# A change to a kernel

A Trainium2 kernel in Tile for eight cores. Each change is traced through the code before it is run; then its result is given, and at the end why.

## The inputs

From the reference program:

~~~python
kernel_name = 'mk_xattn_ffn_d1_seqx_r8_deec02'
~~~

The reference program's inputs, by name, type and shape, before any split over the cores:

~~~text
x: bfloat16 [16, 64, 256]
ctx_512: bfloat16 [16, 64, 64]
L0_xattn_Wq: bfloat16 [2048, 256]
L0_xattn_w_kc_q: bfloat16 [16, 128, 192]
L0_xattn_w_kc_kv: bfloat16 [16, 128, 64]
L0_xattn_W_qr: bfloat16 [16, 192, 64]
L0_xattn_W_kr: bfloat16 [16, 64, 64]
L0_xattn_Wo: bfloat16 [256, 2048]
L0_ffn_router_w: bfloat16 [16, 256]
L0_ffn_expert_bias: bfloat16 [16]
L0_ffn_gate_proj: bfloat16 [16, 256, 224]
L0_ffn_up_proj: bfloat16 [16, 256, 224]
L0_ffn_down_proj: bfloat16 [16, 224, 256]
~~~

## The kernel

This version passes the check below.

~~~python
import numpy as np
from concourse import mybir
BF = mybir.dt.bfloat16
HF = mybir.dt.float16
F32 = mybir.dt.float32
ACT = mybir.ActivationFunctionType
ALU = mybir.AluOpType
AX = mybir.AxisListType
ENG = mybir.EngineType
CORES = ("core_a", "core_b", "hbm")
E, I, H = 16, 224, 256
def input_shard_spec():
    return {
        "x": (CORES, None, None),
        "ctx_512": (CORES, None, None),
        "L0_xattn_Wq": (CORES, None),
        "L0_xattn_w_kc_q": (CORES, None, None),
        "L0_xattn_w_kc_kv": (CORES, None, None),
        "L0_xattn_W_qr": (CORES, None, None),
        "L0_xattn_W_kr": (CORES, None, None),
        "L0_xattn_Wo": (None, CORES),
        "L0_ffn_gate_proj": (CORES, None, None),
        "L0_ffn_up_proj": (CORES, None, None),
    }
def _tables():
    inv = 1.0 / 10000.0 ** (np.arange(0, 64, 2, dtype=np.float32) / 64)
    f = np.arange(64, dtype=np.float32)[:, None] * inv[None, :]
    sin = np.repeat(np.sin(f), 2, axis=-1)
    cos = np.repeat(np.cos(f), 2, axis=-1)
    sin_signed = np.concatenate([-sin[:, :32], sin[:, 32:]], axis=1)
    rope = np.concatenate([cos, sin_signed], axis=1).astype(np.float32)
    rope = np.concatenate([rope, rope], axis=0)
    return rope
def kernel(tc, ins, outs):
    nc = tc.nc
    out = outs[0]
    rope_np = _tables()
    rope_d = nc.inline_tensor(rope_np, name="rope_tab")
    groups = [list(range(8))]
    def after(later, earlier, reason):
        tc.add_manual_dep(
            later.ins, earlier.ins.name,
            mybir.DependencyInfo(mybir.DependencyClass.Sync, mybir.DependencyReason.DATA), reason=reason,
        )
    from contextlib import ExitStack
    with ExitStack() as st:
        sb = st.enter_context(tc.tile_pool(name="sb", bufs=1))
        pp = st.enter_context(tc.psum_pool(name="pp", bufs=1))
        def ps(shape, dt, bank, name):
            return pp.tile(shape, dt, name=name, tag=f"bank{bank}")
        wq = sb.tile([128, 2, 256], BF, name="wq")
        wkcq = sb.tile([128, 2, 192], BF, name="wkcq")
        wqr = sb.tile([96, 2, 128], BF, name="wqr")
        wkr = sb.tile([64, 2, 64], BF, name="wkr")
        wkv = sb.tile([128, 2, 64], BF, name="wkv")
        wo = sb.tile([128, 2, 256], BF, name="wo")
        x_sb = sb.tile([128, 257], BF, name="x_sb")
        kv = sb.tile([128, 2, 64], BF, name="kv")
        rope = sb.tile([128, 128], F32, name="rope")
        ident_t = sb.tile([128, 128], BF, name="ident_t")
        rw = sb.tile([16, 256], BF, name="rw")
        bias = sb.tile([1, 16], BF, name="bias")
        lgu = [sb.tile([128, 2, 2, I], BF, name=n) for n in ("lgate", "lup")]
        gu_all = [[sb.tile([128, 2, 8 * I], BF, name=f"{n}{e}") for e in range(2)] for n in ("gate_all", "up_all")]
        down = [sb.tile([128, 7, 256], BF, name=f"down{g}") for g in range(4)]
        ones_bd = sb.tile([128, 2], HF, name="ones_bd")
        ident = ident_t[:]
        ident_h = sb.tile([128, 128], HF, name="ident_h")
        identh = ident_h[:]
        m_mine = [sb.tile([128, 128], HF, name=f"m_mine{j}") for j in range(2)]
        v_mine = sb.tile([128, 257], HF, name="v_mine")
        m_all = [sb.tile([128, 8, 128], HF, name=f"m_all{j}") for j in range(2)]
        v_all = sb.tile([128, 8, 257], HF, name="v_all")
        o_mine = sb.tile([128, 256], BF, name="o_mine")
        o_all = sb.tile([128, 8, 256], BF, name="o_all")
        eps = sb.tile([128, 1], F32, name="eps")
        ones_row = sb.tile([1, 128], BF, name="ones_row")
        bd = [sb.tile([128, 128], HF, name=f"bd{b}") for b in range(2)]
        junk = sb.tile([128, 512], BF, name="junk")
        cen = sb.tile([128, 2, 257], BF, name="cen")
        avg = sb.tile([128, 128], BF, name="avg")
        one = sb.tile([1, 1], F32, name="one")
        st.enter_context(tc.manual_schedule(engines={ENG.PE, ENG.Activation, ENG.DVE, ENG.SP}))
        gp, upj, dn = ins["L0_ffn_gate_proj"], ins["L0_ffn_up_proj"], ins["L0_ffn_down_proj"]
        nc.sync.dma_start(wq[:], ins["L0_xattn_Wq"].rearrange("(h k) c -> k h c", h=2))
        nc.scalar.dma_start(wkcq[:], ins["L0_xattn_w_kc_q"].rearrange("h k q -> k h q"))
        nc.sync.dma_start(wqr[:], ins["L0_xattn_W_qr"].rearrange("h (p j) r -> p h (j r)", j=2))
        nc.sync.dma_start(wkr[:], ins["L0_xattn_W_kr"].rearrange("h d r -> d h r"))
        nc.scalar.preload_act_table_set("natural_log_exp_and_others")
        dview = dn.rearrange("(r e) (ii b) h -> e r ii (b h)", e=2, b=7)
        def load_down(g, dep=None, ks=range(4)):
            for k in ks:
                ld = nc.sync.dma_start(
                    down[g][32 * k:32 * k + 32].rearrange("p b h -> p (b h)"), dview[g // 2, 4 * (g % 2) + k])
                if dep is not None:
                    after(ld, dep, "in order of use")
        nc.sync.dma_start(x_sb[:, 0:256], ins["x"].rearrange("b s c -> (b s) c"))
        def load_experts(w):
            nc.sync.dma_start(
                lgu[w][:].rearrange("p e j i -> p e (j i)"), (gp, upj)[w].rearrange("e (p j) i -> p e (j i)", j=2))
        load_down(0, None, (0, 1))
        load_experts(1)
        for hh in range(2):
            nc.sync.dma_start(kv[hh * 64:(hh + 1) * 64, :, :], ins["ctx_512"].rearrange("b l d -> l b d"))
        nc.sync.dma_start(rope[:], rope_d[:, :])
        nc.sync.dma_start(wo[:], ins["L0_xattn_Wo"].rearrange("(j p) k -> p j k", p=128))
        nc.sync.dma_start(wkv[:], ins["L0_xattn_w_kc_kv"].rearrange("h k d -> k h d"))
        load_experts(0)
        nc.gpsimd.memset(ident, 0.0)
        nc.gpsimd.affine_select(
            out=ident, in_=ident, compare_op=ALU.not_equal, fill=1.0, base=0, pattern=[[-1, 128]], channel_multiplier=1)
        nc.gpsimd.tensor_copy(identh, ident)
        nc.gpsimd.memset(ones_bd[:], 0.0)
        for hh in range(2):
            nc.gpsimd.memset(ones_bd[64 * hh:64 * hh + 64, hh:hh + 1], 1.0)
        nc.vector.memset(junk[:], 0.0)
        nc.vector.memset(eps[:], 1e-5)
        nc.vector.memset(ones_row[:], 0.5)
        nc.vector.memset(x_sb[:, 256:257], 0.0)
        nc.vector.memset(avg[:], 1.0 / 256)
        nc.vector.memset(one[:], 1.0)
        for b in range(2):
            nc.gpsimd.memset(bd[b][:], 0.0)
        nc.gpsimd.memset(cen[:], -1.0 / 256)
        for j in range(2):
            nc.gpsimd.affine_select(
                out=cen[:, j, 128 * j:128 * j + 128], in_=cen[:, j, 128 * j:128 * j + 128], compare_op=ALU.not_equal,
                fill=255.0 / 256, base=0, pattern=[[-1, 128]], channel_multiplier=1)
        nc.gpsimd.memset(cen[:, :, 256:257], 1.0 / 256)
        def warm(n, name, bank=7):
            jp = ps([128, 512], F32, bank, name)
            for _ in range(n):
                nc.tensor.matmul(jp[:], junk[:, 0:128], junk[:], start=True, stop=True)
        warm(6, "warm0")
        def ln_rstd(mv, rstd):
            nc.scalar.activation(rstd[:], mv[:, 1:2], ACT.Ln, bias=eps[:], scale=1.0)
            nc.scalar.activation(rstd[:], rstd[:], ACT.Exp, scale=-0.5)
        def ln_stats(src, name, defer=False):
            stats = sb.tile([128, 6], F32, name=name + "_st")
            mv = sb.tile([128, 2], F32, name=name + "_mv")
            nc.vector.bn_stats(stats[:], src)
            nc.vector.bn_aggr(mv[:], stats[:])
            rstd = sb.tile([128, 1], F32, name=name + "_rs")
            if not defer:
                ln_rstd(mv, rstd)
            return mv, rstd
        def ln_apply(src, mv, rstd, name):
            xh = sb.tile([128, 256], HF, name=name + "_xh")
            nc.vector.tensor_scalar(xh[:], src, mv[:, 0:1], rstd[:], op0=ALU.subtract, op1=ALU.mult)
            return xh
        pt_sb = sb.tile([96, 2, 2, 256], HF, name="pt_sb")
        wkcq_v = wkcq[:].rearrange("k h (p j) -> k h j p", j=2)
        pts = [ps([96, 2, 256], F32, 1 + h, f"pt{h}") for h in range(2)]
        def p_mm(h):
            for j in range(2):
                nc.tensor.matmul(pts[h][:, j, :], wkcq_v[:, h, j, :], wq[:, h, :], start=True, stop=True)
        p_mm(0)
        wT_p = ps([128, 4, 96], BF, 0, "wT_p")
        for h in range(2):
            nc.tensor.transpose(wT_p[:, h, :], wqr[:, h, :], ident[0:96, 0:96])
        for h in range(2):
            for j in range(2):
                nc.tensor.transpose(wT_p[64 * j:64 * j + 64, 2 + h, 0:64], wkr[:, h, :], ident[0:64, 0:64])
        p_mm(1)
        wT_sb = sb.tile([128, 4, 96], BF, name="wT_sb")
        nc.vector.tensor_copy(wT_sb[:, 0:2, :], wT_p[:, 0:2, :])
        nc.vector.tensor_copy(wT_sb[:, 2:4, 0:64], wT_p[:, 2:4, 0:64])
        nc.scalar.copy(pt_sb[:, 0], pts[0][:])
        nc.scalar.copy(pt_sb[:, 1], pts[1][:])
        a_ps = [ps([96, 2, 64], F32, bk, f"a_ps{bk}") for bk in (3, 6)]
        a_sb = sb.tile([96, 2, 2, 64], HF, name="a_sb")
        for j in range(2):
            sl = slice(64 * j, 64 * j + 64)
            for h in range(2):
                nc.tensor.matmul(a_ps[j][:, h, :], wT_sb[sl, h, :], wT_sb[sl, 2 + h, 0:64], start=True, stop=True)
        warm(1, "warm2")
        for j in range(2):
            nc.vector.tensor_copy(a_sb[:, j], a_ps[j][:])
        mv1, rstd1 = ln_stats(x_sb[:, 0:256], "ln1", defer=True)
        mp = [ps([128, 128], F32, bk, f"mp{bk}") for bk in (4, 7)]
        for jc in range(2):
            for h in range(2):
                for j in range(2):
                    nc.tensor.matmul(
                        mp[jc][:, 64 * h:64 * h + 64], pt_sb[:, h, j, 128 * jc:128 * jc + 128], a_sb[:, j, h, :],
                        start=(j == 0), stop=(j == 1))
        nc.scalar.copy(m_mine[0][:], mp[0][:])
        ln_rstd(mv1, rstd1)
        m_ready = nc.vector.tensor_copy(m_mine[1][:], mp[1][:])
        woT = [ps([128, 257], F32, bk, f"woT{bk}") for bk in (5, 3)]
        for h in range(2):
            for j in range(2):
                nc.tensor.matmul(woT[h][:], wo[:, j, 128 * h:128 * h + 128], cen[:, j, :], start=(j == 0), stop=(j == 1))
        warm(1, "warm3")
        xh1 = ln_apply(x_sb[:, 0:256], mv1, rstd1, "ln1")
        woT_sb = sb.tile([128, 2, 257], HF, name="woT_sb")
        for h in range(2):
            nc.scalar.copy(woT_sb[:, h], woT[h][:])
        xc = sb.tile([128, 256], HF, name="xc")
        xTp = ps([128, 2, 128], HF, 0, "xTp")
        for j in range(2):
            nc.tensor.transpose(xTp[:, j, :], xh1[:, 128 * j:128 * j + 128], identh)
        xT = sb.tile([128, 2, 128], HF, name="xT")
        nc.scalar.copy(xT[:], xTp[:])
        vp = ps([128, 257], F32, 6, "vp")
        for h in range(2):
            nc.tensor.matmul(vp[64 * h:64 * h + 64, :], wkv[:, h, :], woT_sb[:, h, :], start=True, stop=True)
        nc.scalar.copy(v_mine[:], vp[:])
        rc = sb.tile([128, 2, 64], F32, name="rc")
        rs = sb.tile([128, 2, 64], F32, name="rs")
        cosb = rope[:, 0:64].unsqueeze(1).broadcast_to([128, 2, 64])
        nc.vector.tensor_tensor(rc[:], kv[:], cosb, op=ALU.mult)
        for half in range(2):
            sinb = rope[:, 64 + 32 * half:96 + 32 * half].unsqueeze(1).broadcast_to([128, 2, 32])
            nc.vector.tensor_tensor(
                rs[:, :, 32 * half:32 * half + 32], kv[:, :, 32 - 32 * half:64 - 32 * half], sinb, op=ALU.mult
            )
        for b in range(2):
            for hh in range(2):
                sl = slice(64 * hh, 64 * hh + 64)
                nc.vector.tensor_tensor(bd[b][sl, sl], rc[sl, b, :], rs[sl, b, :], op=ALU.add)
        nc.vector.tensor_scalar(xc[:], x_sb[:, 0:256], mv1[:, 0:1], None, op0=ALU.subtract)
        bdT = sb.tile([128, 2, 128], HF, name="bdT")
        ga = [[t[:].rearrange("p j (r i) -> p j r i", r=8) for t in ts] for ts in gu_all]
        with tc.collective(
            replica_groups=groups, shared_outs=[m_all[0][:], m_all[1][:], v_all[:]] + [t[:] for ts in gu_all for t in ts], sems=7) as cc:
            n0 = [cc.remote_dma_broadcast_einops(
                m_all[j][:], m_mine[j][:], remote_sem=cc.sems[6 * j], repeat="R p f -> S p R f") for j in range(2)]
            n1 = cc.remote_dma_broadcast_einops(v_all[:], v_mine[:], remote_sem=cc.sems[1], repeat="R p f -> S p R f")
            ng = {}
            for e in range(2):
                for w in (1, 0):
                    ng[w, e] = sum(cc.remote_dma_broadcast_einops(
                        ga[w][e][:, j], lgu[w][:, e, j, :], remote_sem=cc.sems[2 + 2 * e + w], repeat="R p f -> S p R f")
                        for j in range(2))
            sent = cc.last_trigger
            for j in range(2):
                cc.wait_inc(cc.sems[6 * j], n0[j], acquire=[m_all[j][:]])
            cc.wait_inc(cc.sems[1], n1, acquire=[v_all[:]])
            for e in range(2):
                for w in range(2):
                    cc.wait_inc(cc.sems[2 + 2 * e + w], ng[w, e], acquire=[gu_all[w][e][:]])
        load_down(0, m_ready, (2, 3))
        for ld in (
            nc.sync.dma_start(rw[:], ins["L0_ffn_router_w"][:, :]),
            nc.sync.dma_start(bias[:], ins["L0_ffn_expert_bias"].rearrange("(o e) -> o e", o=1)),
        ):
            after(ld, m_ready, "exchange first")
        tT = sb.tile([128, 8, 128], HF, name="tT")
        stb, spb = [1, 2, 6, 7], [4, 5, 3, 0]
        tps = [ps([128, 2, 128], F32, stb[c], f"tp{c}") for c in range(4)]
        for j in range(2):
            for c in range(4):
                for k in range(2):
                    nc.tensor.matmul(
                        tps[c][:, k, :], m_all[j][:, 2 * c + k, :], xT[:, j, :], start=(j == 0 and k == 0), stop=(j == 1 and k == 1))
            if j == 0:
                bp = ps([128, 2, 128], HF, 3, "bp")
                for b in range(2):
                    nc.tensor.transpose(bp[:, b, :], bd[b][:], identh)
                nc.scalar.copy(bdT[:], bp[:])
        for c in range(4):
            if c % 2 == 0:
                nc.vector.tensor_copy(tT[:, 2 * c:2 * c + 2, :], tps[c][:])
            else:
                nc.scalar.copy(tT[:, 2 * c:2 * c + 2, :], tps[c][:])
        nmax = sb.tile([128, 16], HF, name="nmax")
        eT = sb.tile([128, 8, 128], HF, name="eT")
        rinv = sb.tile([128, 16], HF, name="rinv")
        cx = sb.tile([128, 8, 128], F32, name="cx")
        cT = sb.tile([128, 8, 128], HF, name="cT")
        sps, sts, smc = [None] * 4, [None] * 4, [None] * 4
        def pr(c):
            return slice(2 * c, 2 * c + 2)
        def score(c):
            sps[c] = ps([128, 2, 128], F32, spb[c], f"sp{c}")
            for k in range(2):
                for b in range(2):
                    nc.tensor.matmul(
                        sps[c][64 * b:64 * b + 64, k, :], tT[:, 2 * c + k, 64 * b:64 * b + 64], bdT[:, b, :], start=True, stop=True)
        def rowmax(c):
            nc.vector.tensor_reduce(
                nmax[:, 4 * c:4 * c + 4], sps[c][:].rearrange("p k (h l) -> p (k h) l", h=2), axis=AX.X, op=ALU.max, negate=True)
        def score_t(c):
            sts[c] = ps([128, 2, 128], F32, stb[c], f"sT{c}")
            for b in range(2):
                for h in range(2):
                    sl = slice(64 * h, 64 * h + 64)
                    nc.tensor.matmul(
                        sts[c][sl, :, 64 * b:64 * b + 64], bdT[:, b, sl], tT[:, pr(c), 64 * b:64 * b + 64],
                        start=(b == 0), stop=False)
        def expo(c):
            for k in range(2):
                for h in range(2):
                    n = 4 * c + 2 * k + h
                    nc.tensor.matmul(
                        sts[c][64 * h:64 * h + 64, k, :], nmax[:, n:n + 1].broadcast_to([128, 64]), identh,
                        start=False, stop=(k == 1))
            return nc.scalar.activation(eT[:, pr(c), :], sts[c][:], ACT.Exp)
        def sums(q):
            t = ps([128, 8], F32, (2, 7)[q], f"sums{q}")
            for k in range(4):
                nc.tensor.matmul(t[:, 2 * k:2 * k + 2], eT[:, 4 * q + k, :], ones_bd[:], start=True, stop=True)
            with nc.allow_low_precision("fp16 softmax normalizer"):
                nc.vector.reciprocal(rinv[:, 8 * q:8 * q + 8], t[:])
        def ctx(c):
            smc[c] = ps([128, 2, 128], F32, spb[c], f"smc{c}")
            for b in range(2):
                nc.tensor.matmul(
                    smc[c][:, :, 64 * b:64 * b + 64], bd[b][:], eT[:, pr(c), 64 * b:64 * b + 64], start=True, stop=True)
            nc.scalar.copy(cx[:, pr(c), :], smc[c][:])
        rbs = [None] * 2
        def rbc(q):
            rbs[q] = ps([128, 4, 128], F32, (6, 2)[q], f"rb{q}")
            for k in range(4):
                for h in range(2):
                    n = 8 * q + 2 * k + h
                    nc.tensor.matmul(
                        rbs[q][64 * h:64 * h + 64, k, :], rinv[:, n:n + 1].broadcast_to([128, 64]), identh,
                        start=True, stop=True)
        def norm(c):
            return nc.vector.tensor_tensor(cT[:, pr(c), :], rbs[c // 2][:, 2 * (c % 2):2 * (c % 2) + 2], cx[:, pr(c), :], op=ALU.mult)
        def out_t(c):
            for j in range(2):
                for k in (2 * c, 2 * c + 1):
                    nc.tensor.matmul(
                        ypT[j][:], v_all[:, k, 0:256].rearrange("p (c j) -> p j c", j=2)[:, j, :], cT[:, k, :],
                        start=False, stop=(k == 7))
        for c in range(4):
            score(c)
            rowmax(c)
        for c in range(4):
            score_t(c)
            expo(c)
        sums(0)
        ctx(0)
        ctx(1)
        sums(1)
        rbc(0)
        norm(0)
        ctx(2)
        ctx(3)
        rbc(1)
        rwT = sb.tile([128, 2, 16], BF, name="rwT")
        rwp = ps([128, 2, 16], BF, 4, "rwp")
        for j in range(2):
            nc.tensor.transpose(rwp[:, j, :], rw[:].rearrange("e (p j) -> e j p", j=2)[:, j, :], ident[0:16, 0:16])
        nc.scalar.mul(rwT[:], rwp[:], 0.5)
        ypT = [ps([128, 128], F32, bk, f"ypT{bk}") for bk in (1, 7)]
        for j in range(2):
            nc.tensor.matmul(
                ypT[j][:], xc[:].rearrange("t (p j) -> t j p", j=2)[:, j, :], identh, start=True, stop=False)
        for c in range(4):
            if c:
                nm = norm(c)
            out_t(c)
        load_down(1, nm)
        units = [(g, bs) for g in range(4) for bs in (range(0, 4), range(4, 7))]
        banks = [(2, 4), (7, 5), (1, 0)]
        gu, sgs, sus, aws = {}, {}, {}, {}
        def gate_up(u, which=(0, 1)):
            g, bs = units[u]
            for s in which:
                t = ps([128, 4, 128], F32, banks[u % 3][s], f"gu{u}_{s}")
                wv = gu_all[s][g // 2][:, :, 4 * I * (g % 2):4 * I * (g % 2 + 1)].rearrange("p j (q b) -> p j q b", b=7)
                for n, b in enumerate(bs):
                    for j in range(2):
                        nc.tensor.matmul(t[:, n, :], wv[:, j, :, b], (x2T, x1cT)[s][:, j, :], start=(j == 0), stop=(j == 1))
                gu[u, s] = t
        def act_gu(u, silu=True, dve=True):
            n = len(units[u][1])
            if silu:
                sgs[u] = sb.tile([128, 4, 128], BF, name=f"sg{u}")
                nc.scalar.activation(sgs[u][:, 0:n], gu[u, 0][:, 0:n], ACT.Silu)
            if dve:
                sus[u] = sb.tile([128, 4, 128], BF, name=f"su{u}")
                nc.vector.tensor_tensor(sus[u][:, 0:n], gu[u, 1][:, 0:n], sgs[u][:, 0:n], op=ALU.mult)
        def act_w(u):
            n = len(units[u][1])
            aws[u] = sb.tile([128, 4, 128], BF, name=f"aw{u}")
            nc.vector.tensor_tensor(
                aws[u][:, 0:n], sus[u][:, 0:n], wB[:, units[u][0], :].unsqueeze(1).broadcast_to([128, n, 128]), op=ALU.mult)
        def down_mm(u):
            g, bs = units[u]
            for n, b in enumerate(bs):
                nc.tensor.matmul(op[:], aws[u][:, n, :], down[g][:, b, :], start=(u == 0 and n == 0), stop=(u == 7 and n == 2))
        warm(2, "warm4", 5)
        x1cT = sb.tile([128, 2, 128], BF, name="x1cT")
        sq = sb.tile([128, 2, 128], BF, name="sq")
        for j in range(2):
            nc.scalar.activation(sq[:, j, :], ypT[j][:], ACT.Square)
            nc.vector.tensor_copy(x1cT[:, 1 - j, :], ypT[1 - j][:])
        varB = ps([128, 128], F32, 3, "varB")
        for j in range(2):
            nc.tensor.matmul(varB[:], avg[:], sq[:, j, :], start=(j == 0), stop=(j == 1))
        rstdB = sb.tile([128, 128], F32, name="rstdB")
        nc.scalar.activation(rstdB[:], varB[:], ACT.Ln, bias=eps[:], scale=1.0)
        nc.scalar.activation(rstdB[:], rstdB[:], ACT.Exp, scale=-0.5)
        nc.scalar.preload_act_table_set("silu_and_others")
        x2T = sb.tile([128, 2, 128], HF, name="x2T")
        for j in range(2):
            x2w = nc.vector.tensor_tensor(x2T[:, j, :], ypT[j][:], rstdB[:], op=ALU.mult)
        for g in (2, 3):
            load_down(g, x2w)
        warm(1, "warm5", 5)
        for u in range(3):
            gate_up(u, which=(1,))
        lp = ps([128, 16], F32, 3, "lp")
        for j in range(2):
            nc.tensor.matmul(lp[:], x2T[:, j, :], rwT[:, j, :], start=(j == 0), stop=False)
        nc.tensor.matmul(lp[:], ones_row[:], bias[:], start=False, stop=True)
        top = sb.tile([128, 8], F32, name="top")
        nc.vector.max(top[:], lp[:])
        th = sb.tile([128, 16], F32, name="th")
        nc.scalar.activation(th[:], lp[:], ACT.Tanh, bias=top[:, 0:1], scale=-1.0)
        mask = sb.tile([128, 16], F32, name="mask")
        nc.vector.tensor_scalar(mask[:], lp[:], top[:, 3:4], None, op0=ALU.is_ge)
        den = sb.tile([128, 16], F32, name="den")
        num = sb.tile([128, 16], F32, name="num")
        nc.vector.tensor_scalar(den[:], th[:], 1.0, None, op0=ALU.add)
        nc.vector.scalar_tensor_tensor(num[:], th[:], 1.0, mask[:], op0=ALU.subtract, op1=ALU.mult)
        nc.vector.reciprocal(den[:], den[:])
        wt = sb.tile([128, 16], BF, name="wt")
        sm = sb.tile([128, 1], F32, name="sm")
        nc.vector.scalar_tensor_tensor(wt[:], num[:], -1.0, den[:], op0=ALU.mult, op1=ALU.mult, accum_out=sm[:])
        rsm = sb.tile([128, 1], F32, name="rsm")
        wB = sb.tile([128, 4, 128], BF, name="wB")
        for u in range(3):
            gate_up(u, which=(0,))
        act_gu(0)
        act_gu(1, dve=False)
        yp = ps([128, 257], F32, 6, "yp")
        nc.tensor.matmul(yp[:], ident, x_sb[:], start=True, stop=False)
        for k in range(8):
            nc.tensor.matmul(yp[:], cT[:, k, :], v_all[:, k, :], start=False, stop=(k == 7))
        rsr = ps([128, 1], F32, 3, "rsr")
        nc.tensor.matmul(rsr[:], rstdB[0:1, :], one[:], start=True, stop=True)
        rstd2 = sb.tile([128, 1], F32, name="rstd2")
        nc.vector.tensor_copy(rstd2[:], rsr[:])
        wps = ps([128, 4, 128], F32, 3, "wps")
        for g in range(4):
            for k in range(4):
                e = 2 * (4 * (g % 2) + k) + g // 2
                nc.tensor.matmul(
                    wps[32 * k:32 * k + 32, g, :], wt[:, e:e + 1].broadcast_to([128, 32]), ident, start=True, stop=True)
        nc.scalar.copy(wB[:], wps[:])
        act_gu(1, silu=False)
        x1 = sb.tile([128, 256], F32, name="x1")
        ybar = sb.tile([128, 1], F32, name="ybar")
        nc.scalar.copy(ybar[:], yp[:, 256:257])
        nc.scalar.activation(x1[:], yp[:, 0:256], ACT.Identity, bias=ybar[:])
        op = ps([128, 256], F32, 6, "op")
        for u in range(8):
            if u > 1:
                act_gu(u)
            act_w(u)
            if u == 0:
                nc.vector.reciprocal(rsm[:], sm[:])
                nc.vector.tensor_tensor(rsm[:], rsm[:], rstd2[:], op=ALU.mult)
            if u < 5:
                gate_up(u + 3, which=(1, 0))
            down_mm(u)
        nc.vector.scalar_tensor_tensor(o_mine[:], op[:], rsm[:], x1[:], op0=ALU.mult, op1=ALU.add)
        with tc.collective(replica_groups=groups, shared_outs=[o_all[:]], sems=1) as cc:
            (s2,) = cc.sems
            n2 = cc.remote_dma_broadcast_einops(o_all[:], o_mine[:], remote_sem=s2, repeat="R p f -> S p R f")
            cc.wait_inc(s2, n2, acquire=[o_all[:]])
        nc.sync.dma_start(out.rearrange("(r b) s c -> (b s) r c", r=8), o_all[:])
~~~

## The check

Each version is built for the chip and then run in the instruction-level simulator with its race detector on. The run must end, and the outputs must be finite and agree with the reference within bounds. A version can fail by a data race, a semaphore race, a deadlock, NaN or inf, wrong values, a read of memory that it has not written, or a refusal by the build. The simulator fills memory that was never written with NaN and refuses most reads of bytes that still belong to an earlier tile. Tile gives a tile its slot at its first write; tiles of one tag take their slots in the order in which the code first writes them, while other ready work may be reordered; a deadlock over slots is found when the kernel is built.

## Change 1, to the kernel above

~~~diff
--- before.py
+++ after.py
@@ -96,7 +96,7 @@
                     after(ld, dep, "in order of use")
         nc.sync.dma_start(x_sb[:, 0:256], ins["x"].rearrange("b s c -> (b s) c"))
         def load_experts(w):
-            nc.sync.dma_start(
+            return nc.sync.dma_start(
                 lgu[w][:].rearrange("p e j i -> p e (j i)"), (gp, upj)[w].rearrange("e (p j) i -> p e (j i)", j=2))
         load_down(0, None, (0, 1))
         load_experts(1)
@@ -105,7 +105,6 @@
         nc.sync.dma_start(rope[:], rope_d[:, :])
         nc.sync.dma_start(wo[:], ins["L0_xattn_Wo"].rearrange("(j p) k -> p j k", p=128))
         nc.sync.dma_start(wkv[:], ins["L0_xattn_w_kc_kv"].rearrange("h k d -> k h d"))
-        load_experts(0)
         nc.gpsimd.memset(ident, 0.0)
         nc.gpsimd.affine_select(
             out=ident, in_=ident, compare_op=ALU.not_equal, fill=1.0, base=0, pattern=[[-1, 128]], channel_multiplier=1)
@@ -146,8 +145,8 @@
             return mv, rstd
         def ln_apply(src, mv, rstd, name):
             xh = sb.tile([128, 256], HF, name=name + "_xh")
-            nc.vector.tensor_scalar(xh[:], src, mv[:, 0:1], rstd[:], op0=ALU.subtract, op1=ALU.mult)
-            return xh
+            ins_ = nc.vector.tensor_scalar(xh[:], src, mv[:, 0:1], rstd[:], op0=ALU.subtract, op1=ALU.mult)
+            return xh, ins_
         pt_sb = sb.tile([96, 2, 2, 256], HF, name="pt_sb")
         wkcq_v = wkcq[:].rearrange("k h (p j) -> k h j p", j=2)
         pts = [ps([96, 2, 256], F32, 1 + h, f"pt{h}") for h in range(2)]
@@ -192,7 +191,8 @@
             for j in range(2):
                 nc.tensor.matmul(woT[h][:], wo[:, j, 128 * h:128 * h + 128], cen[:, j, :], start=(j == 0), stop=(j == 1))
         warm(1, "warm3")
-        xh1 = ln_apply(x_sb[:, 0:256], mv1, rstd1, "ln1")
+        xh1, xh1w = ln_apply(x_sb[:, 0:256], mv1, rstd1, "ln1")
+        after(load_experts(0), xh1w, "exchange first")
         woT_sb = sb.tile([128, 2, 257], HF, name="woT_sb")
         for h in range(2):
             nc.scalar.copy(woT_sb[:, h], woT[h][:])
@@ -240,12 +240,12 @@
             for e in range(2):
                 for w in range(2):
                     cc.wait_inc(cc.sems[2 + 2 * e + w], ng[w, e], acquire=[gu_all[w][e][:]])
-        load_down(0, m_ready, (2, 3))
+        load_down(0, xh1w, (2, 3))
         for ld in (
             nc.sync.dma_start(rw[:], ins["L0_ffn_router_w"][:, :]),
             nc.sync.dma_start(bias[:], ins["L0_ffn_expert_bias"].rearrange("(o e) -> o e", o=1)),
         ):
-            after(ld, m_ready, "exchange first")
+            after(ld, xh1w, "exchange first")
         tT = sb.tile([128, 8, 128], HF, name="tT")
         stb, spb = [1, 2, 6, 7], [4, 5, 3, 0]
         tps = [ps([128, 2, 128], F32, stb[c], f"tp{c}") for c in range(4)]
@@ -298,11 +298,11 @@
                         start=False, stop=(k == 1))
             return nc.scalar.activation(eT[:, pr(c), :], sts[c][:], ACT.Exp)
         def sums(q):
-            t = ps([128, 8], F32, (2, 7)[q], f"sums{q}")
             for k in range(4):
-                nc.tensor.matmul(t[:, 2 * k:2 * k + 2], eT[:, 4 * q + k, :], ones_bd[:], start=True, stop=True)
+                n = 8 * q + 2 * k
+                nc.tensor.matmul(sm_p[:, n:n + 2], eT[:, 4 * q + k, :], ones_bd[:], start=True, stop=True)
             with nc.allow_low_precision("fp16 softmax normalizer"):
-                nc.vector.reciprocal(rinv[:, 8 * q:8 * q + 8], t[:])
+                nc.vector.reciprocal(rinv[:, 8 * q:8 * q + 8], sm_p[:, 8 * q:8 * q + 8])
         def ctx(c):
             smc[c] = ps([128, 2, 128], F32, spb[c], f"smc{c}")
             for b in range(2):
@@ -311,7 +311,7 @@
             nc.scalar.copy(cx[:, pr(c), :], smc[c][:])
         rbs = [None] * 2
         def rbc(q):
-            rbs[q] = ps([128, 4, 128], F32, (6, 2)[q], f"rb{q}")
+            rbs[q] = ps([128, 4, 128], F32, (7, 2)[q], f"rb{q}")
             for k in range(4):
                 for h in range(2):
                     n = 8 * q + 2 * k + h
@@ -332,24 +332,25 @@
         for c in range(4):
             score_t(c)
             expo(c)
+        sm_p = ps([128, 16], F32, 2, "sm_p")
         sums(0)
         ctx(0)
         ctx(1)
+        rwT = sb.tile([128, 2, 16], BF, name="rwT")
+        rwp = ps([128, 2, 16], BF, 7, "rwp")
+        for j in range(2):
+            nc.tensor.transpose(rwp[:, j, :], rw[:].rearrange("e (p j) -> e j p", j=2)[:, j, :], ident[0:16, 0:16])
+        nc.scalar.mul(rwT[:], rwp[:], 0.5)
+        ypT = [ps([128, 128], F32, bk, f"ypT{bk}") for bk in (1, 6)]
+        for j in range(2):
+            nc.tensor.matmul(
+                ypT[j][:], xc[:].rearrange("t (p j) -> t j p", j=2)[:, j, :], identh, start=True, stop=False)
         sums(1)
         rbc(0)
         norm(0)
         ctx(2)
         ctx(3)
         rbc(1)
-        rwT = sb.tile([128, 2, 16], BF, name="rwT")
-        rwp = ps([128, 2, 16], BF, 4, "rwp")
-        for j in range(2):
-            nc.tensor.transpose(rwp[:, j, :], rw[:].rearrange("e (p j) -> e j p", j=2)[:, j, :], ident[0:16, 0:16])
-        nc.scalar.mul(rwT[:], rwp[:], 0.5)
-        ypT = [ps([128, 128], F32, bk, f"ypT{bk}") for bk in (1, 7)]
-        for j in range(2):
-            nc.tensor.matmul(
-                ypT[j][:], xc[:].rearrange("t (p j) -> t j p", j=2)[:, j, :], identh, start=True, stop=False)
         for c in range(4):
             if c:
                 nm = norm(c)
@@ -385,11 +386,13 @@
             for n, b in enumerate(bs):
                 nc.tensor.matmul(op[:], aws[u][:, n, :], down[g][:, b, :], start=(u == 0 and n == 0), stop=(u == 7 and n == 2))
         warm(2, "warm4", 5)
+        x2T = sb.tile([128, 2, 128], HF, name="x2T")
         x1cT = sb.tile([128, 2, 128], BF, name="x1cT")
         sq = sb.tile([128, 2, 128], BF, name="sq")
-        for j in range(2):
-            nc.scalar.activation(sq[:, j, :], ypT[j][:], ACT.Square)
-            nc.vector.tensor_copy(x1cT[:, 1 - j, :], ypT[1 - j][:])
+        nc.vector.tensor_copy(x1cT[:, 0, :], ypT[0][:])
+        nc.scalar.copy(x1cT[:, 1, :], ypT[1][:])
+        nc.vector.tensor_tensor(sq[:], x1cT[:], x1cT[:], op=ALU.mult)
+        gate_up(0, which=(1,))
         varB = ps([128, 128], F32, 3, "varB")
         for j in range(2):
             nc.tensor.matmul(varB[:], avg[:], sq[:, j, :], start=(j == 0), stop=(j == 1))
@@ -397,13 +400,11 @@
         nc.scalar.activation(rstdB[:], varB[:], ACT.Ln, bias=eps[:], scale=1.0)
         nc.scalar.activation(rstdB[:], rstdB[:], ACT.Exp, scale=-0.5)
         nc.scalar.preload_act_table_set("silu_and_others")
-        x2T = sb.tile([128, 2, 128], HF, name="x2T")
         for j in range(2):
             x2w = nc.vector.tensor_tensor(x2T[:, j, :], ypT[j][:], rstdB[:], op=ALU.mult)
         for g in (2, 3):
             load_down(g, x2w)
-        warm(1, "warm5", 5)
-        for u in range(3):
+        for u in (1, 2):
             gate_up(u, which=(1,))
         lp = ps([128, 16], F32, 3, "lp")
         for j in range(2):
@@ -429,14 +430,6 @@
             gate_up(u, which=(0,))
         act_gu(0)
         act_gu(1, dve=False)
-        yp = ps([128, 257], F32, 6, "yp")
-        nc.tensor.matmul(yp[:], ident, x_sb[:], start=True, stop=False)
-        for k in range(8):
-            nc.tensor.matmul(yp[:], cT[:, k, :], v_all[:, k, :], start=False, stop=(k == 7))
-        rsr = ps([128, 1], F32, 3, "rsr")
-        nc.tensor.matmul(rsr[:], rstdB[0:1, :], one[:], start=True, stop=True)
-        rstd2 = sb.tile([128, 1], F32, name="rstd2")
-        nc.vector.tensor_copy(rstd2[:], rsr[:])
         wps = ps([128, 4, 128], F32, 3, "wps")
         for g in range(4):
             for k in range(4):
@@ -445,18 +438,23 @@
                     wps[32 * k:32 * k + 32, g, :], wt[:, e:e + 1].broadcast_to([128, 32]), ident, start=True, stop=True)
         nc.scalar.copy(wB[:], wps[:])
         act_gu(1, silu=False)
+        yp = ps([128, 258], F32, 6, "yp")
+        nc.tensor.matmul(yp[:, 257:258], rstdB[0:1, :], one[:], start=True, stop=True)
+        nc.tensor.matmul(yp[:, 0:257], ident, x_sb[:], start=True, stop=False)
+        for k in range(8):
+            nc.tensor.matmul(yp[:, 0:257], cT[:, k, :], v_all[:, k, :], start=False, stop=(k == 7))
         x1 = sb.tile([128, 256], F32, name="x1")
-        ybar = sb.tile([128, 1], F32, name="ybar")
-        nc.scalar.copy(ybar[:], yp[:, 256:257])
-        nc.scalar.activation(x1[:], yp[:, 0:256], ACT.Identity, bias=ybar[:])
-        op = ps([128, 256], F32, 6, "op")
+        ybar = sb.tile([128, 2], F32, name="ybar")
+        op = ps([128, 256], F32, 3, "op")
         for u in range(8):
             if u > 1:
                 act_gu(u)
             act_w(u)
-            if u == 0:
+            if u == 2:
+                nc.scalar.copy(ybar[:], yp[:, 256:258])
+                nc.scalar.activation(x1[:], yp[:, 0:256], ACT.Identity, bias=ybar[:, 0:1])
                 nc.vector.reciprocal(rsm[:], sm[:])
-                nc.vector.tensor_tensor(rsm[:], rsm[:], rstd2[:], op=ALU.mult)
+                nc.vector.tensor_tensor(rsm[:], rsm[:], ybar[:, 1:2], op=ALU.mult)
             if u < 5:
                 gate_up(u + 3, which=(1, 0))
             down_mm(u)
~~~

### Trace

1. Hunks in order:
 - `load_experts` returns its DMA; the early `load_experts(0)` goes.
 - `ln_apply` returns `xh, ins_`; `load_experts(0)` is reissued behind `xh1w`.
 - `load_down(0, ..., (2, 3))`, `rw` and `bias` depend on `xh1w` instead of `m_ready`.
 - `sums` writes one shared `sm_p` [128,16] in bank 2 (before: tiles in 2 and 7). `rb0` moves from bank 6 to 7.
 - The `rwp` block moves up and goes from bank 4 to 7. `ypT` moves up and takes banks 1 and 6 instead of 1 and 7.
 - `x2T` is declared earlier. `sq` comes from `x1cT` on DVE. `gate_up(0, which=(1,))` precedes `varB`. `warm5` goes.
 - `rsr`/`rstd2` go; `yp` grows to 258 columns and moves after `wps`. `ybar` becomes [128,2], `op` moves to bank 3, and the `ybar`/`x1`/`rsm` work moves to `u == 2`.

2. Names. `ln_apply` has one caller, which unpacks two values. `after` needs `.ins` on both arguments; `tensor_scalar` and `dma_start` return the same kind of object as `m_ready` and `ld` did. `rstd2` and `rsr` have no remaining reader, since the `rsm` product now takes `ybar[:, 1:2]`. `sm_p` is bound before `sums(0)` is called. `(x2T, x1cT)[s]` evaluates both names at the early `gate_up(0, which=(1,))`; both are assigned just above, and index 1 reads only `x1cT`.

3. Could SP wait in a circle on `xh1w`? SP follows the written order: weights, `x_sb`, two parts of `down[0]`, `lgu[1]`, `kv`, `rope`, `wo`, `wkv`, then `load_experts(0)`. `xh1w` needs `x_sb`, `mv1` and `rstd1`. DVE work ahead of it includes `m_ready`, whose sources are `wq`, `wkcq`, `wqr` and `wkr`, all issued before the held DMA. ACT reaches `ln_rstd(mv1, rstd1)` without a later load. Nothing DVE or ACT needs up to `xh1w` sits behind the hold.

4. Does the exchange read `lgu[0]` too early? The DMA into `lgu[w]` is still traced before the broadcasts that read `lgu[w][:, e, j, :]`, so the tile dependency holds them. The seven `cc.sems` and their counts are untouched. A later gate send delays `gu_all[0]`, whose first PE reader is far downstream.

5. Softmax sums. For q=0, k=0..3, columns 0..7 of `sm_p` are written; for q=1, columns 8..15. `rinv[:, 8*q:8*q+8]` reads the matching columns, and `rbc` uses n = 8q+2k+h, so the indices agree. Each matmul is complete with start and stop. The PSUM page of the Trainium skill says `first_mm` clears bits over the bank but leaves data, so finished columns survive. May `sums(1)` write bank 2 while DVE runs the first reciprocal? Both accesses belong to one tile, and Tile serialises same-bank accesses of two engines within a tensor.

6. Bank 2 in order: `tp1`, `sT1`, `sm_p`, `rb1`, `gu0_0`. `sm_p` waits for `expo(1)`. Its last reader is the second reciprocal, written before `norm(0)` on DVE. PE reaches `rbc(1)` after `sums(1)`, so `rb1` gets its slot. `gu0_0` waits for `norm(2)` and `norm(3)`, already issued.

7. Bank 7: `tp3`, `sT3`, `rwp`, `rb0`, `gu1_0`. `rwp` waits for `expo(3)`; `rb0` waits for `nc.scalar.mul(rwT[:], rwp[:], 0.5)`. ACT has the two `cx` copies before that multiply, fed by `ctx(0)` and `ctx(1)`, which PE issues before the `rwp` transposes. The `rw` DMA depends only on `xh1w`. PE therefore stalls at most, with no cycle.

8. The `ypT` groups open earlier: can another start clear their bits? Banks 1 and 6 hold `sT0` and `sT2` before, both drained by `expo`. Between the opening matmuls and `out_t(3)` PE writes `sm_p` (2), `rb0` (7), `smc2` (3), `smc3` (0) and `rb1` (2). None is 1 or 6; the old `rb0` bank 6 would have met `ypT[1]`, and it was moved. The accumulation stays intact.

9. `x1cT`: DVE copies slot 0 and ACT copies slot 1, so both are written before `sq` and `gate_up`. `sq` is now the square of the bf16-rounded value; rounding averages over 256 channels into the variance, a tiny shift. The product has two SBUF inputs at partition 0, a legal DVE form.

10. Early `gate_up(0, which=(1,))` takes bank 4, after `smc0`, which its ACT copy has drained; `rwp` no longer sits there. `gate_up(1)` takes bank 5 after `warm4`, and `gate_up(2)` takes bank 0 after `smc3`. Each of the three up tiles is made once: u=0 early, u=1,2 in the loop. Gate tiles then take 2, 7 and 1; bank 1 frees after `x2T` reads `ypT[0]`. ACT's `Silu` and DVE's `act_gu` find all entries of `gu`.

11. Bank 3: `smc2`, `varB`, `lp`, `wps`, `op`. `lp` is read by max, Tanh and the mask, all before `wt`, which `wps` needs. `op` is first written in `down_mm(0)` and waits for the `wB` copy, already issued on ACT and needed by `act_w(0)` too. No other tile claims bank 3 while `op` accumulates through u=7.

12. `yp` [128,258] F32 is 1032 bytes, inside one 2 KiB bank. Bank 6 was `ypT[1]`, released after the `x2T` product. The column 257 matmul comes first, then `yp[:, 0:257]` with `start=True` clears bits of the whole bank. Does this lose column 257? Only bits are cleared; no later matmul covers that column, so the value `rstdB[0]` × 1 per token stays for ACT to read. The reverse order would have broken the group; here it does not.

13. Loop tail. At u=0, `act_w(0)`, `gate_up(3)` in banks 4 and 2 (both `gu0` tiles read by `act_gu(0)`), then `down_mm(0)`. At u=2, after `act_gu(2)` and `act_w(2)`, ACT reads `yp[:, 256:258]` into `ybar`, then forms `x1` with `bias=ybar[:, 0:1]`; DVE forms 1/`sm` times `ybar[:, 1:2]`, the old `rstd2`. `yp` was fully issued on PE before the loop. `gate_up(5)` takes 0 and 1, drained by `act_gu(2)`. At u=7, `down_mm(7)` closes `op`, and the final DVE op reads one PSUM input with `rsm` and `x1` written.

14. No fault stands. The riskiest new access is the rstd column sharing `yp`'s bank, closed by writing it before the `start=True` of `yp[:, 0:257]`; next is `ypT[1]` in bank 6, closed by `(7, 2)[q]` for `rb`. The forecast is that the version passes.

Verdict before the run: it passes the check (chance of passing: 88 in 100).

### Result

The version passed the check.

## Why change 1 passed

A near version deadlocked:

~~~text
concourse.bass_interp.DeadlockException: Deadlock detected!
Tile rb0_421 (needed by I-422, InstMatmult from kernel.py::318) is waiting for a slot of tag 'bank7' of pool 'pp' (bufs=1); all of that tag's slots are held by rwp_409.
If the tiles on a line above must be live at the same time, raise bufs= for their tag or give some of them another tag.
Core 0, ins I-423, InstMatmult from kernel.py::318 deadlocked waiting for instruction I-422, InstMatmult from kernel.py::318 to start in instruction I-423
Core 0, ins I-424, InstMatmult from kernel.py::318 deadlocked waiting for instruction I-422, InstMatmult from kernel.py::318 to start in instruction I-424
[cut]
~~~

From that version to this one:

~~~diff
--- before.py
+++ after.py
@@ -341,4 +341,5 @@
         for j in range(2):
             nc.tensor.transpose(rwp[:, j, :], rw[:].rearrange("e (p j) -> e j p", j=2)[:, j, :], ident[0:16, 0:16])
+        nc.scalar.mul(rwT[:], rwp[:], 0.5)
         ypT = [ps([128, 128], F32, bk, f"ypT{bk}") for bk in (1, 6)]
         for j in range(2):
@@ -356,5 +357,4 @@
             out_t(c)
         load_down(1, nm)
-        nc.scalar.mul(rwT[:], rwp[:], 0.5)
         units = [(g, bs) for g in range(4) for bs in (range(0, 4), range(4, 7))]
         banks = [(2, 4), (7, 5), (1, 0)]
@@ -440,6 +440,6 @@
         act_gu(1, silu=False)
         yp = ps([128, 258], F32, 6, "yp")
+        nc.tensor.matmul(yp[:, 257:258], rstdB[0:1, :], one[:], start=True, stop=True)
         nc.tensor.matmul(yp[:, 0:257], ident, x_sb[:], start=True, stop=False)
-        nc.tensor.matmul(yp[:, 257:258], rstdB[0:1, :], one[:], start=True, stop=True)
         for k in range(8):
             nc.tensor.matmul(yp[:, 0:257], cT[:, k, :], v_all[:, k, :], start=False, stop=(k == 7))
~~~

The easiest place to break was bank 7, where `rwp` and `rb0` share one slot. `rb0` gets it only when the last reader of `rwp`, `nc.scalar.mul(rwT[:], rwp[:], 0.5)`, has run. In this version that line stands directly after the transposes. On ACT it follows the copies of `ctx(0)` and `ctx(1)`, whose matmuls PE issues before the `rwp` transposes, so nothing it needs lies behind `rbc(0)`.

The near version had the multiply after `load_down(1, nm)`. The message names the held slot: `rb0_421`, needed by I-422, waits for tag 'bank7', held by `rwp_409`. The list is cut before any ACT entry, so the rest is read from the code and likely: the multiply sat on ACT behind the `cx` copies of `ctx(2)` and `ctx(3)`, and those matmuls sat on PE behind `rbc(0)`, which closes the circle. The deciding rule, one slot per tag freed only after its tile's last use, here the multiply, fits the message and the code's `bufs=1`.

The near version also started column 257 of `yp` after the `ident` matmul. By the PSUM page, that `start=True` would clear the bank's bits, so the next matmul would overwrite the `x_sb` term. Not run: the deadlock came first.

On a chip. No chip run of this version is shown, and a pass in the simulator leaves that open.

The trace in hindsight. Step 7 decided it: it put the multiply before `rb0` and listed the ACT work ahead of it, and the near version's message bears out that this is where the change could hang. Step 12 saw the other risk, that the reverse order of the two `start=True` matmuls in `yp` breaks the group; the passing version has the safe order, and the reverse order is not run. Recounted: 258 × 4 = 1032 bytes; `sm_p` columns 0..7 and 8..15; the bank orders of 2, 3, 6 and 7 all agree with the code. The pass bears out step 9 in that squaring the bf16-rounded value stays within the check's bounds. Step 4 used the printed dependency, and no step rested on left-out lines.

To carry over. When a PSUM tile is moved onto a tag with one slot, check that its last reader comes, in each engine's written order, before any work that waits behind the next tile of that tag. When two groups share a bank and a quadrant, check that no `start=True` there falls between the first and last matmul of an open group.
